# A change to a kernel

A Trainium2 kernel in raw Bass. Each change is traced through the code before it is run; then its result is given, and at the end why.

## The inputs

From the reference program:

~~~python
kernel_name = 'mk_seq_preln_d1_jaxref_r8_62a4be'
~~~

The reference program's inputs, by name, type and shape:

~~~text
L0_attn_hidden_states: float32 [8, 512, 128]
L0_attn_Wq: float32 [128, 1024]
L0_attn_Wk: float32 [128, 1024]
L0_attn_Wv: float32 [128, 1024]
L0_attn_Wo: float32 [1024, 128]
L0_attn_rel_bias: float32 [32, 16]
L0_ffn_keys: float32 [16, 128]
L0_ffn_w1: float32 [16, 512, 128]
L0_ffn_b1: float32 [16, 512]
L0_ffn_w2: float32 [16, 128, 512]
L0_ffn_b2: float32 [16, 128]
L0_ffn_rw: float32 [16, 128]
L0_ffn_rb: float32 [16]
~~~

## The kernel

This version passes the check below. Parts that the changes do not touch are left out, as marked.

~~~python
from contextlib import ExitStack
import concourse.bass as bass
from concourse import mybir
F32 = mybir.dt.float32
F32R = mybir.dt.float32r
BF16 = mybir.dt.bfloat16
U32 = mybir.dt.uint32
I32 = mybir.dt.int32
ALU = mybir.AluOpType
ACT = mybir.ActivationFunctionType
AX = mybir.AxisListType
P = 128
DH = 64
TC = 4
TOP = 4
EPS = 1e-5
BIG = 3.0e38
def layer_kernel(nc, x, wq, wk, wv, wo, rel_bias, onehot, ident, expert_no, before_tok, region, home_row, pad,
                 block_no, segs, experts, b2, keys_t, rw_t, rb, out):
    T, D = x.shape
    S = TC * P
    NB = T // S
    LAST = NB - 1
    NCH = T // P
    H = wq.shape[1] // DH
    NPR = H // 2
    NE = rb.shape[1]
    F = experts.shape[2] * P // (P + D + 1)
    FC = F // P
    NBUCKET = rel_bias.shape[0]
    ROLL = 2 * S
    STRIP = S + (TC - 1) * P
    NEAR = 3 * P
    FAR = (STRIP - NEAR) // 2
    VW = 2 * P
    TILES = 2 * TC
    CHUNKS = NPR * TILES
    VISITS = NPR * TC
    BK = P // TC
    BC = 2
    BLK = BC * P
    REGION = T + BLK
    UN = 8
    NBLK = (T * TOP + NE * (BLK - 1)) // BLK
    NTAB = -(-NBLK // UN) * UN
    REST = (NBLK - 1) // UN
    END = NBLK - REST * UN
    EARLY = 4 * UN
    FULL = NB - 2
    assert EARLY <= (FULL * S * TOP - NE * (BLK - 1)) // BLK
    NLATE = NTAB - EARLY
    PEEL = 3 * UN
    LEAD = 4
    LAG = 2
    BCH = 512 // BLK
    W2, B1, B2 = F, 2 * F, 2 * F + FC
    EW = B2 + D
    SUMS = TOP * TC
    YB = 2
    JOIN = NBLK - (NB - 2) * TOP
    LD_EX = NE * 2 * 16
    LD_R = 9 * 16
    SLOT, SHIFT = REGION // BLK, BLK.bit_length() - 1
    assert REGION % BLK == 0
    with ExitStack() as ctx:
        def sb(name, shape, dt=F32, stack=ctx):
            return stack.enter_context(nc.sbuf_tensor(name, shape, dt))
        def sem(name):
            return ctx.enter_context(nc.semaphore(name))
# ... lines 70 to 116 left out
        PROBS = 2 * TC * S
        AHEAD = max(0, NE * EW - (H - 2) * STRIP)
# ... lines 119 to 121 left out
        params = shared[:, 0:NE * EW]
# ... lines 123 to 148 left out
        roll_dram = nc.dram_tensor("roll_dram", [H, ROLL], F32, kind="Internal").ap()
        pt_dram = nc.dram_tensor("pt_dram", [2, 2, P, TC, TC * 2 * BK], F32, kind="Internal").ap()
        xs_dram = nc.dram_tensor("xs_dram", [NE * REGION + BLK, D + 1], F32, kind="Internal").ap()
        y_dram = nc.dram_tensor("y_dram", [TOP * T, D], F32, kind="Internal").ap()
        y_rows = y_dram.rearrange("(n p k c) d -> n p k c d", p=P, k=TOP, c=TC)
        banks = [ctx.enter_context(nc.psum_tensor(f"bank{n}", [P, 512], F32)) for n in range(8)]
        ps_s, ps_t, ps_a, ps_o = banks[0:4], banks[4:6], banks[6], banks[7]
# ... lines 156 to 170 left out
        c_rdy, c_cp, o_rdy, res_rdy = (sem(n) for n in ("c_rdy", "c_cp", "o_rdy", "res_rdy"))
# ... lines 172 to 183 left out
        xbt_hi = sb("xbt_hi", [P, 2, BLK], F32R)
        xbt_lo = sb("xbt_lo", [P, 2, BLK], F32R)
        w1_hi = sb("w1_hi", [P, 2, F], F32R)
        w1_lo = sb("w1_lo", [P, 2, F], F32R)
        xb = sb("xb", [P, UN, BC, D + 1])
        home = sb("home", [P, UN, BC], I32)
        act_h = sb("act_h", [P, 2, FC, BLK])
        yb = sb("yb", [P, UN, BC, D])
        warm = sb("warm", [P, TC])
        pad_sb = sb("pad_sb", [P, BC * (D + 1)])
        pad_at = sb("pad_at", [1, NE], I32)
        yk = shared[:, NE * EW:NE * EW + YB * TOP * S].rearrange("p (a k c d) -> p a k c d", k=TOP, c=TC, d=D)
        ps_xt, ps_y, ps_h = banks[0], banks[1], (banks[2:4], banks[4:6])
        def hidden_bank(q, f):
            return ps_h[q % 2][f // BCH][:, f % BCH * BLK:(f % BCH + 1) * BLK]
        ld_pad = sem("ld_pad")
        pad_rdy, pads_sent = sem("pad_rdy"), sem("pads_sent")
        ld_xb = [sem(f"ld_xb{j}") for j in range(UN)]
        xbt_rdy, xbhi_rdy, xblo_rdy, w1hi_rdy, w1lo_rdy = (sem(n) for n in (
            "xbt_rdy", "xbhi_rdy", "xblo_rdy", "w1hi_rdy", "w1lo_rdy"))
        hh_rdy, gelu_rdy = sem("hh_rdy"), sem("gelu_rdy")
        y_mm, home_rdy, yb_rdy = sem("y_mm"), sem("home_rdy"), sem("yb_rdy")
        y_sent = [sem(f"y_sent{j}") for j in range(UN)]
        ld_y = [[sem(f"ld_y{a}_{k}") for k in range(TOP)] for a in range(YB)]
        summed = sem("summed")
        st_out = sem("st_out")
        FIRST, OTHERS = slice(0, VW), slice(VW, H * DH)
        def far_strips(a, first, end):
            return strips[:, first:end, a * (FAR + NEAR):a * (FAR + NEAR) + FAR]
        def far_bias(a, first, end):
            return far_sb[:, a, first:end].unsqueeze(2).broadcast_to([P, end - first, FAR])
        def pair_after(b, i, k):
            return divmod(b * NPR + i + k, NPR)
        def before(b, i, k):
            return divmod(b * NPR + i - k, NPR)
        def score_bank(v, hh):
            return ps_s[(2 * v + hh) % 4]
        def route_bank(n):
            return ps_a if n == LAST else ps_t[1]
        def run_steps(step, drain):
            for b in range(NB):
                for i in range(NPR):
                    step(b, i)
            drain()
        def exists(b):
            return b >= 0
        def goes_on(b):
            return b <= LAST
        def route_act(act, n, stage_no):
            if stage_no == 0:
                act.wait_ge(xt2_rdy, n + 1)
                act.activation(xt[:], route_bank(n)[:], ACT.Copy).then_inc(xcp_rdy, 1)
            else:
                act.wait_ge(diff_rdy, n + 1)
                act.activation(ev[:], diff[:], ACT.Exp).then_inc(ev_rdy, 1)
        def route_pe(pe, n, stage_no):
            to = route_bank(n)
            if stage_no == 0:
                pe.wait_ge(xn2, (n + 1) * TC)
                for c in range(TC):
                    mm = pe.transpose(to[:, c * P:(c + 1) * P], copies[:, c, 0, 0:D], idn[:])
                mm.then_inc(xt2_rdy, 1)
            elif stage_no == 1:
                pe.wait_ge(xcp_rdy, n + 1)
                for c in range(TC):
                    mm = pe.matmul(to[:, c * NE:(c + 1) * NE], xt[:, c * P:(c + 1) * P], rk[:], start=True, stop=True)
                mm.then_inc(l_rdy, 1)
            else:
                pe.wait_ge(mask_rdy, n + 1)
                pe.matmul(to[:, 0:TC * NE], before_bf[:], mask[:].rearrange("p c e -> p (c e)"),
                          start=True, stop=False, skip_group_check=True)
                for c in range(TC):
                    mm = pe.matmul(to[:, (c + 1) * NE:(TC + 1) * NE], ones_bf[:],
                                   mask[:, c:c + 1, :].broadcast_to([P, TC - c, NE]),
                                   start=False, stop=True, skip_group_check=True)
                mm.then_inc(rank_rdy, 1)
        SCATTERS = TC * TOP
        SENT = SCATTERS // 2 * 16
        def route_pool(pool, n, stage_no):
            if stage_no == "rstd":
                if n:
                    for parity in range(2):
                        pool.wait_ge(sent[parity], n * SENT)
                    pool.nop(nofuse=True)
                pool.wait_ge(ve2, n + 1)
                pool.tensor_tensor(rstd[:, 1], var_eps[:, 1], minus_half[:], ALU.pow).then_inc(rstd2, 1)
            elif stage_no == "copy":
                if n == 0:
                    pool.wait_ge(ld_r, LD_R)
                pool.wait_ge(xn2, (n + 1) * TC)
                pool.nop(nofuse=True)
                pool.tensor_copy(copies[:, :, 1, 0:D], copies[:, :, 0, 0:D]).then_inc(copy_rdy, 1)
                pool.tensor_copy(copies[:, :, :, D], home_sb[:, bass.ds(n * TC, TC), 0:2]).then_inc(copy_rdy, 1)
            else:
                k, c = stage_no // TC, stage_no % TC
                if stage_no == 0:
                    pool.wait_ge(copy_rdy, n * 4 + 2)
                    pool.wait_ge(slot_rdy, n + 1)
                    pool.nop(nofuse=True)
                if k >= 2 and c == 0:
                    pool.wait_ge(sent[k % 2], n * SENT + SENT // 2)
                    pool.nop(nofuse=True)
                    pool.tensor_copy(copies[:, :, k % 2, D:D + 1], home_sb[:, bass.ds(n * TC, TC), k:k + 1])\
                        .then_inc(copy_rdy, 1)
                    pool.wait_ge(copy_rdy, n * 4 + k + 1)
                    pool.nop(nofuse=True)
                pool.indirect_dma_start(xs_dram, bass.IndirectOffsetOnAxis(
                    ap=slot[:, c * TOP + k:c * TOP + k + 1], axis=0), copies[:, c, k % 2, :], None).then_inc(sent[k % 2], 16)
        def moments_of(dve, n, q, stage_no, st, mv, ve):
            if stage_no == 0:
                for c in range(TC):
                    dve.bn_stats(stats[:, q, c, :], x_all[:, bass.ds(n * TC + c, 1), :]).then_inc(st, 1)
            elif stage_no == 1:
                dve.wait_ge(st, (n + 1) * TC)
                dve.nop(nofuse=True)
                for c in range(TC):
                    dve.bn_aggr(moments[:, q, c, :], stats[:, q, c, :]).then_inc(mv, 1)
            else:
                dve.wait_ge(mv, (n + 1) * TC)
                dve.tensor_scalar(var_eps[:, q], moments[:, q, :, 1], EPS, None, ALU.add).then_inc(ve, 1)
        def normalise(dve, n, q, to, ready, done):
            dve.wait_ge(ready, n + 1)
            for c in range(TC):
                dve.tensor_scalar(to[:, c, :], x_all[:, bass.ds(n * TC + c, 1), :], moments[:, q, c, 0:1],
                                  rstd[:, q, c:c + 1], ALU.subtract, ALU.mult).then_inc(done, 1)
        def route_dve(dve, n, stage_no):
            if stage_no == 0:
                dve.wait_ge(res_rdy, n + 1)
                dve.nop(nofuse=True)
            if stage_no < 3:
# ... lines 314 to 316 left out
            elif stage_no == 4:
                dve.wait_ge(l_rdy, n + 1)
                dve.tensor_tensor(lg[:], route_bank(n)[:, 0:TC * NE].rearrange("p (c e) -> p c e", e=NE),
                                  lconst[:].unsqueeze(1).broadcast_to([P, TC, NE]), ALU.add).then_inc(lg_rdy, 1)
            elif stage_no == 5:
                dve.wait_ge(lg_rdy, n + 1)
# ... lines 323 to 339 left out
            elif stage_no == 9:
                dve.wait_ge(pick_rdy, n + 1)
                with nc.allow_low_precision(reason="zeros and ones, exact"):
                    dve.tensor_reduce(mask[:], picked[:].rearrange("p c k e -> p c e k"), AX.X, ALU.add).then_inc(mask_rdy, 1)
            elif stage_no == 10:
                dve.wait_ge(ev_rdy, n + 1)
# ... lines 346 to 371 left out
        ROUTE_STAGES = 17
        caps = picked[:].rearrange("p c k e -> p (c k e)")[:, 0:FULL * NE]
        def plan_of(part):
            groups, blocks = (FULL, slice(0, EARLY)) if part == 0 else (NB, slice(EARLY, NTAB))
            return groups, groups * NE, blocks, blocks.stop - blocks.start, 0 if part else 1
        def plan_pe(pe, part, bank, stage_no):
            groups, q, blocks, nb, cap = plan_of(part)
            if stage_no == 0:
                pe.wait_ge(carry_rdy, groups)
                if cap:
                    pe.wait_ge(caps_rdy, 1)
                for a in range(2):
                    mm = pe.matmul(bank[0:q, a:a + 1], hist[:, 1 - a:1 - a + groups, :].rearrange("p g e -> p (g e)"),
                                   idn[:, 0:1], start=True, stop=True)
                if cap:
                    mm = pe.matmul(bank[0:q, 2:3], caps, idn[:, 0:1], start=True, stop=True)
                mm.then_inc(plan_mm[part], 1)
            elif stage_no == 1:
                pe.wait_ge(planned[part], 5)
                pe.matmul(bank[0:q, 3:4], before_bf[0:q, 0:q], count[0:q, :], start=True, stop=True).then_inc(plan_mm[part], 1)
            else:
                pe.wait_ge(planned[part], 12)
                pe.matmul(bank[0:1, 64:64 + nb], segs_sb[0:q, 4:5], within[0:q, 0:nb], start=True, stop=True)
                pe.matmul(bank[0:1, 128:128 + nb], ones[0:q, 0:1], row_of[0:q, 0:nb], start=True, stop=True)\
                    .then_inc(plan_mm[part], 1)
        def plan_dve(dve, part, bank, stage_no):
            groups, q, blocks, nb, cap = plan_of(part)
            now = planned[part]
            if stage_no == "caps":
                dve.wait_ge(carry_rdy, groups)
                dve.tensor_copy(caps.rearrange("p (g e) -> p g e", e=NE), hist[:, groups:groups + 1, :].broadcast_to([P, groups, NE]))\
                    .then_inc(caps_rdy, 1)
            elif stage_no == 0:
                dve.wait_ge(plan_mm[part], 1)
                dve.scalar_tensor_tensor(fill[0:q, 0:2 + cap], bank[0:q, 0:2 + cap], 0.0, segs_sb[0:q, 0:2 + cap], ALU.add, ALU.add)\
                    .then_inc(now, 1)
                dve.wait_ge(now, 1)
                dve.tensor_scalar(fill[0:q, 0:2 + cap], fill[0:q, 0:2 + cap], SHIFT, None, ALU.logical_shift_right).then_inc(now, 1)
                dve.wait_ge(now, 2)
                dve.tensor_copy(level[0:q, 0:2 + cap], fill[0:q, 0:2 + cap]).then_inc(now, 1)
            elif stage_no == 1:
                dve.wait_ge(now, 3)
                if cap:
                    dve.tensor_scalar(level[0:q, 0:2], level[0:q, 0:2], level[0:q, 2:3], None, ALU.min).then_inc(now, 1)
                else:
                    dve.tensor_tensor(level[:, 1:2], level[:, 1:2], done[:, 0:1], ALU.subtract).then_inc(now, 1)
                dve.wait_ge(now, 4)
                with nc.allow_low_precision(reason="small whole numbers, exact"):
                    dve.tensor_tensor(count[0:q, :], level[0:q, 0:1], level[0:q, 1:2], ALU.subtract).then_inc(now, 1)
                dve.tensor_tensor(start[0:q, :], level[0:q, 1:2], segs_sb[0:q, 3:4], ALU.add).then_inc(now, 1)
            elif stage_no == 2:
                dve.wait_ge(plan_mm[part], 2)
                dve.tensor_copy(first[0:q, :], bank[0:q, 3:4]).then_inc(now, 1)
                dve.tensor_tensor(ends[0:q, :], bank[0:q, 3:4], count[0:q, :], ALU.add).then_inc(now, 1)
                dve.wait_ge(now, 6)
                dve.tensor_tensor(base[0:q, :], start[0:q, :], bank[0:q, 3:4], ALU.subtract).then_inc(now, 1)
            elif stage_no == 3:
                dve.wait_ge(now, 9)
                dve.tensor_scalar(within[0:q, 0:nb], blkno_sb[0:q, 0:nb], first[0:q, :], None, ALU.is_ge).then_inc(now, 1)
                dve.wait_ge(now, 10)
                dve.scalar_tensor_tensor(within[0:q, 0:nb], blkno_sb[0:q, 0:nb], ends[0:q, :], within[0:q, 0:nb],
                                         ALU.is_lt, ALU.mult).then_inc(now, 1)
                dve.wait_ge(now, 11)
                dve.scalar_tensor_tensor(row_of[0:q, 0:nb], blkno_sb[0:q, 0:nb], base[0:q, :], within[0:q, 0:nb],
                                         ALU.add, ALU.mult).then_inc(now, 1)
            elif stage_no == 4:
                dve.wait_ge(plan_mm[part], 3)
                dve.tensor_copy(par_at[:, blocks], bank[0:1, 64:64 + nb]).then_inc(at_rdy, 1)
                dve.tensor_scalar(row_at[:, blocks], bank[0:1, 128:128 + nb], float(BLK), float(NE * REGION), ALU.mult, ALU.add)\
                    .then_inc(at_rdy, 1)
            else:
                dve.wait_ge(no_done, 1)
                dve.tensor_scalar(done[0:q, 1:2], ends[0:q, :], float(EARLY), None, ALU.min).then_inc(now, 1)
                dve.wait_ge(now, 13)
                dve.scalar_tensor_tensor(done[0:q, 0:1], first[0:q, :], float(EARLY), done[0:q, 1:2], ALU.min, ALU.subtract)\
                    .then_inc(now, 1)
        PLAN_DVE = {(LAST, 0): (1,), (LAST, 1): (3,)}
        PLAN_DVE_LATE = {(LAST - 1, NPR - 2): ("caps",), (LAST - 1, NPR - 1): (0,), (LAST, 0): (2,), (LAST, 1): (4,), (LAST, 2): (5,)}
        PLAN_PE = {(LAST - 1, NPR - 1): 0, (LAST, 0): 1, (LAST, 1): 2}
        ROUTE_DVE = {2: (0, 1, 2), 3: (3,), 4: (7, 8, 9), 5: (15, 16)}
        ROUTE_DVE_LATE = {3: (4, 5, 6), 4: (13, 14), 5: (10, 11, 12)}
        ROUTE_PE = {3: 0}
        ROUTE_PE_MID = {3: 1, 4: 2}
        ROUTE_ACT = {3: 0, 5: 1}
        ROUTE_POOL = {(2, 2): ("rstd",), (3, 2): ("copy",)}
        SCATTER_AT = [(5, 0), (5, 1)] + [(i, v) for i in (6, 7, 8, 9) for v in range(3)] + [(10, 0), (10, 1)]
        LAST_SCATTERS = [(i, v) for i in (5, 6) for v in range(TC)] + [(7, 0)]
        assert len(SCATTER_AT) == SCATTERS and NPR == 8
        def scatters_at(b, i, v):
            if 0 <= b - 2 < LAST - 1 and (i + NPR, v) in SCATTER_AT:
                yield b - 2, SCATTER_AT.index((i + NPR, v))
            if 0 <= b - 1 < LAST - 1 and (i, v) in SCATTER_AT:
                yield b - 1, SCATTER_AT.index((i, v))
            if b == LAST and (i, v) in LAST_SCATTERS:
                yield LAST - 1, LAST_SCATTERS.index((i, v))
        def starts(m, lag):
            return not isinstance(m, int) or m >= lag
        def load_at(eng, regs, table, it):
            for q in range(0, UN if regs else 0, 4):
                eng.load(regs[LAG + q:LAG + q + 4], table[0:1, bass.ds(it * UN + q, 4)])
        def run_blocks(eng, step, drain, made, regs=None, table=None, rest=None, looped=REST):
            def keep():
                for j in range(LAG if regs else 0):
                    eng.reg_mov(regs[j], regs[UN + j])
            def load(it):
                load_at(eng, regs, table, it)
            for j in range(made, UN):
                step(j, j)
            for it in range(1, PEEL // UN):
                keep()
                load(it)
                for j in range(UN):
                    step(it * UN + j, j)
            for first, end in ((PEEL // UN, EARLY // UN), (EARLY // UN, looped)):
                if first == EARLY // UN and rest:
                    rest()
                with eng.Fori(first, end) as it:
                    keep()
                    load(it)
                    for j in range(UN):
                        step(it * UN + j, j)
            for it in range(looped, REST):
                keep()
                load(it)
                for j in range(UN):
                    step(it * UN + j, j)
            keep()
            load(REST)
            for j in range(END):
                step(REST * UN + j, j)
            drain()
        TAIL_PE = {6: 0, 7: 1, 9: 2}
        TAIL_ACT = {6: 0, 8: 1}
        TAIL_DVE = {5: (3,), 7: (4, 5, 6), 8: (7, 8, 9), 9: (10, 11, 13, 14), 10: (12, 15, 16)}
        TAIL_POOL = {1: ("rstd",), 3: ("copy",)}
        TAIL_POOL.update({8 + q: (2 * q, 2 * q + 1) for q in range(6)})
        TAIL_POOL.update({14 + q: (12 + q,) for q in range(4)})
        TAIL_PLAN_PE = {11: 0, 14: 1, 17: 2}
        TAIL_PLAN_DVE = {12: 0, 13: 1, 15: 2, 16: 3, 18: 4}
        PADS = 20
        def complete(n):
            return min(NBLK, max(EARLY + NE, (S * TOP * (n + 1) + NE * (BLK - 1)) // BLK))
        assert max(TAIL_POOL) < PEEL
        FETCH_FROM = JOIN + 3
        FETCH = {FETCH_FROM: range(YB)}
        STORE = {JOIN + (n + 1) * TOP + UN: n for n in range(NB) if JOIN + (n + 1) * TOP + UN < NBLK}
        LATE_STORES = len(STORE)
# ... lines 519 to 521 left out
        def _(sp):
# ... lines 523 to 531 left out
            def load_strips(g):
                sp.dma_start(strips[:, g * TC:(g + 1) * TC, FAR:FAR + NEAR],
                             bass.AP(roll_dram.tensor, g * TC * ROLL + FAR, [[1, P], [ROLL, TC], [1, NEAR]]))\
                    .then_inc(ld_strip[g], 16)
            def load_expert(e):
                sp.dma_start(params[:, e * EW:e * EW + B2], experts[e]).then_inc(ld_ex, 16)
                sp.dma_start(params[:, e * EW + B2:(e + 1) * EW], b2[e:e + 1, :].broadcast_to([P, D])).then_inc(ld_ex, 16)
            load_strips(0)
            sp.dma_start(x_all[:, TC:2 * TC, :], x[S:2 * S].rearrange("(n p) d -> p n d", p=P)).then_inc(ld_x1, 16)
            for to, src in ((keys_sb, keys_t), (rw_sb, rw_t), (lrow, rb.broadcast_to([P, NE])), (eno, expert_no), (before_sb, before_tok),
                            (home_sb, home_row.rearrange("p (n k) -> p n k", k=TOP)),
                            (blkno_sb, block_no.broadcast_to([P, NLATE])), (segs_sb, segs)):
                sp.dma_start(to[:], src).then_inc(ld_r, 16)
            sp.dma_start(hist[:, 0, :], region).then_inc(ld_r, 16)
            load_strips(1)
# ... lines 547 to 566 left out
            def free_to(b, i):
                return AHEAD if b < LAST else AHEAD + 2 * STRIP * (i + 1)
            loaded = [0]
            def load_table():
                sp.wait_ge(c_rdy, NB * NPR)
                sp.dma_start(pad_sb[:], pad).then_inc(ld_pad, 16)
                sp.wait_ge(ld_pad, 16)
                sp.dma_start(xs_dram[NE * REGION:NE * REGION + BLK, :].rearrange("(p c) d -> p (c d)", c=BC), pad_sb[:])\
                    .then_inc(ld_pad, 16)
            ends_at = [sp.alloc_register(f"end{e}") for e in range(4)]
            rows = [sp.alloc_register(f"row{j}") for j in range(LAG + UN)]
            def fill_up():
                sp.wait_ge(pad_rdy, 1)
                for e in range(NE):
                    if e % 4 == 0:
                        sp.load(ends_at, pad_at[0:1, e:e + 4])
                    end = sp.snap(ends_at[e % 4], min_val=0, max_val=NE * REGION - BLK)
                    sp.dma_start(xs_dram[bass.ds(end, BLK), :].rearrange("(p c) d -> p (c d)", c=BC), pad_sb[:])\
                        .then_inc(pads_sent, 16)
            def block_rows(m, j):
# ... lines 587 to 593 left out
                row = sp.snap(rows[LAG + j], min_val=0, max_val=NE * REGION)
                sp.dma_start(xb[:, j], xs_dram[bass.ds(row, BLK), :].rearrange("(p c) d -> p c d", c=BC)).then_inc(ld_xb[j], 16)
                if isinstance(m, int):
                    if m in FETCH:
                        for n in FETCH[m]:
                            fetch(n)
                    if m in STORE:
                        store(STORE[m])
                        fetch(STORE[m] + YB)
            def fetch(n):
                if n >= YB:
                    sp.wait_ge(summed, (n - YB + 1) * SUMS)
                for j in range(UN):
                    sp.wait_ge(y_sent[j], BC * 16 * -(-(complete(n) - j) // UN))
                for k in range(TOP):
                    sp.dma_start(yk[:, n % YB, k], y_rows[n, :, k]).then_inc(ld_y[n % YB][k], 16)
            def store(n):
                sp.wait_ge(summed, (n + 1) * SUMS)
                sp.dma_start(out[n * S:(n + 1) * S, :].rearrange("(n p) d -> p n d", p=P),
                             x_all[:, n * TC:(n + 1) * TC, :]).then_inc(st_out, 16)
            def rest():
                sp.wait_ge(at_rdy, 4)
                sp.wait_ge(ld_pad, 32)
                for parity in range(2):
                    sp.wait_ge(sent[parity], NB * SENT)
                sp.wait_ge(pads_sent, NE * 16)
            def first_rows():
                sp.wait_ge(k_rdy, NB * NPR)
                sp.wait_ge(at_rdy, 2)
                for parity in range(2):
                    sp.wait_ge(sent[parity], (LAST - 1) * SENT)
                load_at(sp, rows, row_at, 0)
                for j in range(LEAD - 1):
                    block_rows(j, j)
            def step(b, i):
                turn_weights(b, i)
                n = b * NPR + i + 1
                if 2 <= n < NB:
                    sp.dma_start(x_all[:, n * TC:(n + 1) * TC, :],
                                 x[n * S:(n + 1) * S].rearrange("(n p) d -> p n d", p=P)).then_inc(ld_x, 16)
                if b == LAST:
                    sp.wait_ge(neg_rdy, LAST * CHUNKS + (i + 1) * TILES)
                for _ in range(2 if b == LAST else 1 if b == 1 else 0):
                    if loaded[0] < NE and (loaded[0] + 1) * EW <= free_to(b, i):
                        load_expert(loaded[0])
                        loaded[0] += 1
# ... lines 640 to 642 left out
            for n in range(LATE_STORES, NB):
                store(n)
                if n + YB < NB:
                    fetch(n + YB)
            sp.wait_ge(st_out, 16 * NB)
        @block.gpsimd
        def _(pool):
            pool.memset(minus_half[:], -0.5).then_inc(half_rdy, 1)
            pool.memset(done[:], 0.0).then_inc(no_done, 1)
            pool.memset(ones[:], 1.0).then_inc(one_rdy, 1)
            pool.memset(ones_bf[:], 1.0).then_inc(one_rdy, 1)
            pool.wait_ge(half_rdy, 1)
            def rsqrt(n):
                pool.wait_ge(ve_rdy, n + 1)
                pool.tensor_tensor(rstd[:, 0], var_eps[:, 0], minus_half[:], ALU.pow).then_inc(rstd_rdy, 1)
            def normalise_probs(b, i, v):
                pool.wait_ge(rinv_rdy, b * VISITS + i * TC + v + 1)
                pool.nop(nofuse=True)
                for hh in range(2):
                    tile = prob[:, v, hh, :]
                    pool.tensor_scalar(tile, tile, rinv[:, 2 * v + hh:2 * v + hh + 1], 1.0, ALU.mult, ALU.mult)\
                        .then_inc(norm_rdy, 1)
            def step(b, i):
                for v in range(TC):
                    normalise_probs(b, i, v)
                    if b == 0 and i < NPR // 2:
                        a, h = v % 2, H // 2 + 2 * i + v // 2
                        pool.tensor_copy(far_strips(a, h, h + 1), far_bias(a, h, h + 1)).then_inc(far_late, 1)
                    if (i, v) == (0, 3) and b < LAST:
                        rsqrt(b + 1)
                    for n, q in scatters_at(b, i, v):
                        route_pool(pool, n, q)
                    if exists(b - 1):
                        for stage_no in ROUTE_POOL.get((i, v), ()):
                            route_pool(pool, b - 1, stage_no)
            rsqrt(0)
            pool.wait_ge(far_cp, 1)
            run_steps(step, lambda: None)
            last_row = pool.alloc_register("last_row")
            pool.reg_mov(last_row, TOP * T - 1)
            for q in range(len(LAST_SCATTERS), SCATTERS):
                route_pool(pool, LAST - 1, q)
            def block_out(m, j):
                pool.wait_ge(home_rdy, m + 1)
                pool.wait_ge(yb_rdy, m + 1)
                pool.nop(nofuse=True)
                for c in range(BC):
                    pool.indirect_dma_start(y_dram, bass.IndirectOffsetOnAxis(ap=home[:, j, c:c + 1], axis=0), yb[:, j, c, :],
                                            None, bounds_check=last_row, oob_is_err=False).then_inc(y_sent[j], 16)
                if isinstance(m, int):
                    for q in TAIL_POOL.get(m, ()):
                        route_pool(pool, LAST, q)
            run_blocks(pool, block_out, lambda: None, 0)
        @block.scalar
        def _(act):
            def tokens_hi(n):
                act.wait_ge(xt_rdy, n + 1)
                act.activation(xnt_hi[:], ps_t[1][:], ACT.Copy).then_inc(xhi_rdy, 1)
            def keys_hi(b, i, bank):
                act.wait_ge(k_rdy, b * NPR + i + 1)
                act.activation(k_hi[:, i % 2, :], bank[:], ACT.Copy).then_inc(khi_rdy, 1)
            def queries_hi(b, i, bank):
                act.wait_ge(q_rdy, b * NPR + i + 1)
                act.activation(q_hi[:, i % 2, :], bank[:], ACT.Copy).then_inc(qhi_rdy, 1)
            def values(b, i, bank):
                act.wait_ge(v_rdy, b * NPR + i + 1)
                act.activation(v_sb[:, i // 2 % 2, 2 * (i % 2):2 * (i % 2) + 2, :].rearrange("p c d -> p (c d)"), bank[:],
                               ACT.Copy).then_inc(v_cp, 1)
            def exps(b, i, v, hh):
                n = 2 * v + hh
                act.wait_ge(neg_rdy, b * CHUNKS + TILES * i + n + 1)
                act.activation(prob[:, v, hh, :], prob[:, v, hh, :], ACT.Exp,
                               bias=nmax[:, n:n + 1], scale=-1.0, accum_out=rsum[:, n:n + 1]).then_inc(exp_rdy, 1)
            def weights_t(b, i, v, hh):
                act.wait_ge(t_rdy, (b * NPR + i) * 4 + 2 * (v - 2) + hh + 1)
                act.activation(pt_e[:, hh, :, (v - 2) * P:(v - 1) * P], ps_t[hh][:].rearrange("p (j q) -> p j q", j=TC), ACT.Copy)\
                    .then_inc(pt_cp, 1)
            def context(b, i):
                act.wait_ge(c_rdy, b * NPR + i + 1)
                act.activation(ctxt[:, ::-1], ps_a[:], ACT.Copy).then_inc(c_cp, 1)
            at = [act.alloc_register(f"a_at{j}") for j in range(LAG + UN)]
            def turned_hi(m, q):
                act.wait_ge(xbt_rdy, m + 1)
                act.activation(xbt_hi[:, q % 2, :], ps_xt[:, 0:BLK], ACT.Copy).then_inc(xbhi_rdy, 1)
            def expert_hi(m, q):
                w = act.snap(at[LAG + q], min_val=0, max_val=(NE - 1) * EW)
                act.activation(w1_hi[:, q % 2, :], params[:, bass.ds(w, F)], ACT.Copy).then_inc(w1hi_rdy, 1)
            def gelu(m, q):
                w = act.snap(at[LAG + q], min_val=0, max_val=(NE - 1) * EW)
                for f in range(FC):
                    if f % BCH == 0:
                        act.wait_ge(hh_rdy, m * (FC // BCH) + f // BCH + 1)
                    act.activation(act_h[:, q % 2, f, :], hidden_bank(q, f), ACT.Gelu,
                                   bias=params[:, bass.ds(w + (B1 + f), 1)]).then_inc(gelu_rdy, 1)
            def block_act(m, j):
                turned_hi(m, j)
                expert_hi(m, j)
                if isinstance(m, int) and m in TAIL_ACT:
                    route_act(act, LAST, TAIL_ACT[m])
                if starts(m, 1):
                    gelu(m - 1, j - 1)
            def blocks_end():
                gelu(NBLK - 1, END - 1)
# ... lines 746 to 800 left out
            def weights_hi(n, cols):
                act.activation(w_hi[n][:, cols], stage[n][:, cols], ACT.Copy).then_inc(w_hi_rdy, 1)
# ... lines 803 to 811 left out
            tokens_hi(0)
            act.wait_ge(ld_w[1], 16)
            weights_hi(1, FIRST)
            act.wait_ge(ld_w[2], 16)
            weights_hi(2, FIRST)
            weights_hi(0, OTHERS)
            keys_hi(0, 0, ps_s[2])
            queries_hi(0, 0, ps_o)
            weights_hi(1, OTHERS)
            weights_hi(2, OTHERS)
            run_steps(step, drain)
            run_blocks(act, block_act, blocks_end, LEAD, at, par_at, lambda: act.wait_ge(at_rdy, 4))
        @block.vector
        def _(dve):
            def tokens_lo(n):
                dve.wait_ge(xhi_rdy, n + 1)
                dve.tensor_tensor(xnt_lo[:], ps_t[1][:], xnt_hi[:].bitcast(F32), ALU.subtract).then_inc(xlo_rdy, 1)
            def keys_lo(b, i, bank):
                dve.wait_ge(khi_rdy, b * NPR + i + 1)
                dve.tensor_tensor(k_lo[:, i % 2, :], bank[:], k_hi[:, i % 2, :].bitcast(F32), ALU.subtract).then_inc(klo_rdy, 1)
            def queries_lo(b, i, bank):
                dve.wait_ge(qhi_rdy, b * NPR + i + 1)
                dve.tensor_tensor(q_lo[:, i % 2, :], bank[:], q_hi[:, i % 2, :].bitcast(F32), ALU.subtract).then_inc(qlo_rdy, 1)
            def scores(b, i, v, hh):
                n = 2 * v + hh
# ... lines 837 to 846 left out
                dve.tensor_tensor_reduce(prob[:, v, hh, :], score_bank(v, hh)[:], strips[:, 2 * i + hh, v * P:v * P + S],
                                         -1.0, BIG, ALU.add, ALU.min, nmax[:, n:n + 1]).then_inc(neg_rdy, 1)
            def reciprocal(b, i, v):
                dve.wait_ge(exp_rdy, b * CHUNKS + TILES * i + 2 * v + 2)
                dve.reciprocal(rinv[:, 2 * v:2 * v + 2], rsum[:, 2 * v:2 * v + 2]).then_inc(rinv_rdy, 1)
            def turn_blocks(b, i, v):
                if later_turn(b, i):
                    dve.wait_ge(pt_wr[v], 64 * (b * NPR + i))
                for hh in range(2):
                    dve.wait_ge(norm_rdy, b * CHUNKS + TILES * i + 2 * v + hh + 1)
                    if hh == 0:
                        dve.nop(nofuse=True)
                    dve.transpose(turned[:, v, :, :, hh, :].rearrange("p k j r -> p j k r"),
                                  prob[:, v, hh, :].rearrange("p (j k c) -> p j k c", k=TC, c=BK)).then_inc(tr_rdy, 1)
            def later_turn(b, i):
                return b * NPR + i > 0
            def residual(b):
                dve.wait_ge(o_rdy, b + 1)
                dve.tensor_tensor(x_all[:, bass.ds(b * TC, TC), :], ps_o[:].rearrange("p (c d) -> p c d", c=TC),
                                  x_all[:, bass.ds(b * TC, TC), :], ALU.add).then_inc(res_rdy, 1)
            def routing_constants(part):
                if part == 0:
                    dve.wait_ge(ld_r, LD_R)
                    dve.tensor_copy(before_bf[:], before_sb).then_inc(bf_rdy, 1)
                    dve.tensor_tensor(keys2[:], keys_sb[:], keys_sb[:], ALU.mult).then_inc(k2_rdy, 1)
                    dve.scalar_tensor_tensor(rk[:], keys_sb[:], 2.0, rw_sb[:], ALU.mult, ALU.add).then_inc(rk_rdy, 1)
                else:
                    dve.wait_ge(kk_rdy, 1)
                    dve.tensor_tensor(lconst[:], lrow[:], ps_t[1][:, 0:NE], ALU.subtract).then_inc(lc_rdy, 1)
            def weights_lo(n, cols, order):
                dve.wait_ge(w_hi_rdy, order)
                dve.tensor_tensor(w_lo[n][:, cols], stage[n][:, cols], w_hi[n][:, cols].bitcast(F32), ALU.subtract)\
                    .then_inc(w_lo_rdy, 1)
            def extras(b, i):
# ... lines 881 to 886 left out
                if b < LAST:
                    if (b, i) == (1, 0):
                        dve.wait_ge(ld_x, 16 * (NB - 2))
                    if i == 0 and b:
                        for stage_no in range(3):
# ... lines 892 to 916 left out
            def combine(n, k):
                dve.wait_ge(ld_y[n % YB][k], 16 * (n // YB + 1))
                for c in range(TC):
                    if k:
                        dve.wait_ge(summed, n * SUMS + (k - 1) * TC + c + 1)
                    here = x_all[:, n * TC + c, :]
                    dve.scalar_tensor_tensor(here, yk[:, n % YB, k, c, :], wt[:, n * TC + c, k:k + 1], here,
                                             ALU.mult, ALU.add).then_inc(summed, 1)
            at = [dve.alloc_register(f"v_at{j}") for j in range(LAG + UN)]
            def turned_lo(m, q):
                dve.wait_ge(xbhi_rdy, m + 1)
                dve.tensor_tensor(xbt_lo[:, q % 2, :], ps_xt[:, 0:BLK], xbt_hi[:, q % 2, :].bitcast(F32),
                                  ALU.subtract).then_inc(xblo_rdy, 1)
            def expert_lo(m, q):
                w = dve.snap(at[LAG + q], min_val=0, max_val=(NE - 1) * EW)
                dve.wait_ge(w1hi_rdy, m + 1)
                dve.tensor_tensor(w1_lo[:, q % 2, :], params[:, bass.ds(w, F)], w1_hi[:, q % 2, :].bitcast(F32),
                                  ALU.subtract).then_inc(w1lo_rdy, 1)
            def finish(m, q):
                j = q % UN
                w = dve.snap(at[LAG + q], min_val=0, max_val=(NE - 1) * EW)
                dve.wait_ge(ld_xb[j], 16 * ((m - j) // UN + 1) if isinstance(m, int) else (m - j) * (16 // UN) + 16)
                if not isinstance(m, int) or m >= UN:
                    dve.wait_ge(y_sent[j], (m - j) * (BC * 16 // UN))
                dve.tensor_copy(home[:, j, :], xb[:, j, :, D]).then_inc(home_rdy, 1)
                dve.wait_ge(y_mm, m + 1)
                dve.tensor_tensor(yb[:, j], ps_y[:, 0:BC * D].rearrange("p (c d) -> p c d", d=D),
                                  params[:, bass.ds(w + B2, D)].unsqueeze(1).broadcast_to([P, BC, D]), ALU.add)\
                    .then_inc(yb_rdy, 1)
            def block_dve(m, j):
                turned_lo(m, j)
                expert_lo(m, j)
                if isinstance(m, int):
                    for stage_no in TAIL_DVE.get(m, ()):
                        route_dve(dve, LAST, stage_no)
                    if m == min(TAIL_PLAN_DVE) - 1:
                        dve.wait_ge(carry_rdy, NB)
                        dve.tensor_copy(pad_at[:], hist[0:1, NB, :]).then_inc(pad_rdy, 1)
                    if m in TAIL_PLAN_DVE:
                        plan_dve(dve, 1, ps_o, TAIL_PLAN_DVE[m])
                    if m >= JOIN:
                        combine(*divmod(m - JOIN, TOP))
                if starts(m, LAG):
                    finish(m - LAG, j - LAG)
            def blocks_end():
                finish(NBLK - 2, END - 2)
                finish(NBLK - 1, END - 1)
                for n in range(NB - 2, NB):
                    for k in range(TOP):
                        combine(n, k)
            def step(b, i):
                up = pair_after(b, i, 1)
# ... lines 969 to 1019 left out
        def _(pe):
            def tokens_t(n):
                pe.wait_ge(xn_rdy, (n + 1) * TC)
                for c in range(TC):
                    mm = pe.transpose(ps_t[1][:, c * P:(c + 1) * P], xn[:, c, :], idn[:])
                mm.then_inc(xt_rdy, 1)
            def three(to, a_hi, a_lo, b_hi, b_lo):
                pe.matmul(to, a_lo, b_hi, start=True, stop=False)
                pe.matmul(to, a_hi, b_lo, start=False, stop=False)
                return pe.matmul(to, a_hi, b_hi, start=False, stop=True)
            def project_k(i, bank):
                cols = slice(i * P, (i + 1) * P)
                three(bank[:], w_hi[0][:, cols], w_lo[0][:, cols], xnt_hi[:], xnt_lo[:]).then_inc(k_rdy, 1)
            def project_q(i, bank):
                cols = slice(i * P, (i + 1) * P)
                three(bank[:], w_hi[1][:, cols], w_lo[1][:, cols], xnt_hi[:, ::-1], xnt_lo[:, ::-1]).then_inc(q_rdy, 1)
            def project_v(i, bank):
                cols = slice(i // 2 * VW, (i // 2 + 1) * VW)
                for a in range(2):
                    c = 2 * (i % 2) + a
                    tok = slice(c * P, (c + 1) * P)
                    mm = three(bank[:, a * VW:(a + 1) * VW], xnt_hi[:, tok], xnt_lo[:, tok],
                               w_hi[2][:, cols], w_lo[2][:, cols])
                mm.then_inc(v_rdy, 1)
            def scores(b, i, v):
                done = b * CHUNKS + TILES * i + 2 * v - 2
# ... lines 1046 to 1051 left out
                for m, (q, k) in enumerate(terms):
                    for hh in range(2):
# ... lines 1054 to 1056 left out
                        if m == 2:
                            mm.then_inc(s_rdy, 1)
            def weights_t(b, i, v, hh):
                n = b * NPR + i
                pe.wait_ge(norm_rdy, TILES * n + 2 * v + hh + 1)
                if v == 3:
                    pe.wait_ge(pt_cp, 4 * n + hh + 1)
                elif hh == 0:
                    pe.wait_ge(klo_rdy, min(n + 2, NB * NPR))
                else:
                    aside_taken(b, i)
                for j in range(TC):
                    mm = pe.transpose(ps_t[hh][:, j * P:(j + 1) * P], prob[:, v, hh, j * P:(j + 1) * P], idn[:])
                mm.then_inc(t_rdy, 1)
            def weigh_late(b, i):
                n = b * NPR + i
                pe.wait_ge(pt_cp, 4 * n + 4)
                for j in range(TC):
                    for hh in range(2):
                        col = (i % 2) * P + DH * hh
                        pe.matmul(ps_a[DH * hh:DH * hh + DH, 2 * P:4 * P], v_sb[:, i // 2 % 2, j, col:col + DH],
                                  pt_e[:, hh, j, :], start=(j == 0), stop=(j == TC - 1))
            def weigh_early(b, i):
                n = b * NPR + i
                for v in range(2):
                    pe.wait_ge(pt_rd[v], 16 * (n + 1))
                for j in range(TC):
                    for hh in range(2):
                        col = (i % 2) * P + DH * hh
                        mm = pe.matmul(ps_a[DH * hh:DH * hh + DH, 0:2 * P], v_sb[:, i // 2 % 2, j, col:col + DH],
                                       pt_d[:, :, :, j, hh, :].rearrange("p v a r -> p (v a) r"),
                                       start=(j == 0), stop=(j == TC - 1))
                mm.then_inc(c_rdy, 1)
            def project_out(b, i):
                pe.wait_ge(c_cp, b * NPR + i + 1)
                if i == 0 and exists(b - 1):
                    pe.wait_ge(res_rdy, b)
                for c in range(TC):
                    mm = pe.matmul(ps_o[:, c * D:(c + 1) * D], ctxt[:, c * P:(c + 1) * P], wo_sb[:, i, :],
                                   start=(i == 0 and c == 0), stop=(i == NPR - 1), skip_group_check=True)
                if i == NPR - 1:
                    mm.then_inc(o_rdy, 1)
            def aside(b, i):
                if i in ROUTE_PE and exists(b - 1):
                    pe.wait_ge(pt_cp, 4 * (b * NPR + i))
                    route_pe(pe, b - 1, ROUTE_PE[i])
            def aside_mid(b, i):
                if (b, i) == (0, 1):
                    pe.wait_ge(pt_cp, 4)
                    pe.wait_ge(one_rdy, 2)
                    pe.wait_ge(k2_rdy, 1)
                    pe.matmul(ps_t[1][:, 0:NE], ones[:], keys2[:], start=True, stop=True).then_inc(kk_rdy, 1)
                if i in ROUTE_PE_MID and exists(b - 1):
                    pe.wait_ge(pt_cp, 4 * (b * NPR + i))
# ... lines 1111 to 1133 left out
            def turn(m, q):
                j = q % UN
                if not isinstance(m, int) or m >= 1:
                    pe.wait_ge(xblo_rdy, m)
                pe.wait_ge(ld_xb[j], 16 * (m // UN + 1) if isinstance(m, int) else (m - j) * (16 // UN) + 16)
                for c in range(BC):
                    mm = pe.transpose(ps_xt[:, c * P:(c + 1) * P], xb[:, j, c, 0:D], idn[:])
                mm.then_inc(xbt_rdy, 1)
            def hidden(m, q):
                if not isinstance(m, int) or m >= 2:
                    pe.wait_ge(gelu_rdy, m * FC - FC)
                pe.wait_ge(xblo_rdy, m + 1)
                pe.wait_ge(w1lo_rdy, m + 1)
                hi, lo = xbt_hi[:, q % 2, :], xbt_lo[:, q % 2, :]
                for f in range(FC):
                    to, units = hidden_bank(q, f), slice(f * P, (f + 1) * P)
                    pe.matmul(to, w1_lo[:, q % 2, units], hi, start=True, stop=False)
                    pe.matmul(to, w1_hi[:, q % 2, units], lo, start=False, stop=False)
                    mm = pe.matmul(to, w1_hi[:, q % 2, units], hi, start=False, stop=True)
                    if f % BCH == BCH - 1:
                        mm.then_inc(hh_rdy, 1)
            def second(m, q):
                w = pe.snap(at[LAG + q], min_val=0, max_val=(NE - 1) * EW)
                if not isinstance(m, int) or m >= 1:
                    pe.wait_ge(yb_rdy, m)
                pe.wait_ge(gelu_rdy, m * FC + FC)
                for c in range(BC):
                    for f in range(FC):
                        mm = pe.matmul(ps_y[:, c * D:(c + 1) * D], act_h[:, q % 2, f, c * P:(c + 1) * P],
                                       params[:, bass.ds(w + (W2 + f * D), D)], start=(f == 0), stop=(f == FC - 1))
                mm.then_inc(y_mm, 1)
            def block_pe(m, j):
                turn(m, j)
                if isinstance(m, int) and m in TAIL_PE:
                    if TAIL_PE[m] == 2:
                        pe.wait_ge(lg_rdy, NB)
                    route_pe(pe, LAST, TAIL_PE[m])
                if isinstance(m, int) and m in TAIL_PLAN_PE:
                    if TAIL_PLAN_PE[m] == 0:
                        pe.wait_ge(res_rdy, NB)
                    plan_pe(pe, 1, ps_o, TAIL_PLAN_PE[m])
                if starts(m, 1):
                    hidden(m - 1, j - 1)
                if starts(m, LAG):
                    second(m - LAG, j - LAG)
            def blocks_end():
                hidden(NBLK - 1, END - 1)
                second(NBLK - 2, END - 2)
                second(NBLK - 1, END - 1)
            def step(b, i):
                one, two, up = before(b, i, 1), before(b, i, 2), pair_after(b, i, 1)
                n = b * NPR + i
                if (b, i) == (LAST, NPR - 1):
# ... lines 1187 to 1221 left out
                if exists(one[0]):
# ... lines 1223 to 1225 left out
                    if (b, i) == (LAST, NPR - 1):
                        pe.wait_ge(neg_rdy, NB * CHUNKS - 3)
                        turn(0, 0)
                    weigh_early(*one)
            def drain():
                weights_t(LAST, NPR - 1, 2, 0)
                weights_t(LAST, NPR - 1, 2, 1)
                pe.wait_ge(neg_rdy, NB * CHUNKS)
                pe.wait_ge(ld_ex, LD_EX)
                hidden(0, 0)
# ... lines 1236 to 1249 left out
            for a in range(2):
                pe.matmul(ps_s[a][0:H, :], rb_sb[:], onehot_sb[:, a, :], start=True, stop=True).then_inc(roll_mm, 1)
            for a, m in ((0, 0), (1, ROLL // 2 - 1)):
                mm = pe.matmul(ps_t[0][:, a * H:(a + 1) * H], onehot_sb[:, a, m:m + 1].broadcast_to([NBUCKET, P]), rb_sb[:],
                               start=True, stop=True)
            mm.then_inc(far_mm, 1)
            pe.wait_ge(ld_i, 16)
            tokens_t(0)
# ... lines 1258 to 1266 left out
_INS = ["x", "wq", "wk", "wv", "wo", "rel_bias", "onehot", "ident", "expert_no", "before_tok", "region", "home_row", "pad",
         "block_no", "segs", "experts", "b2", "keys_t", "rw_t", "rb"]
def kernel(**inputs):
# ... lines 1270 to 1275 left out
    B, S, D = hs.shape
    NBUCKET, H = a["L0_attn_rel_bias"].shape
    E, F, _ = a["L0_ffn_w1"].shape
# ... lines 1279 to 1296 left out
    arrays = {
# ... lines 1298 to 1300 left out
        "expert_no": np.tile(np.arange(E, dtype=f32), (128, 1)),
        "before_tok": np.triu(np.ones((128, 128), f32), 1), "region": np.tile(np.arange(E, dtype=f32) * (B * S + 256), (128, 1)),
# ... lines 1303 to 1313 left out
    args = [nc.dram_tensor(f"in_{k}", arrays[k].shape, mybir.dt.from_np(arrays[k].dtype), kind="ExternalInput").ap()
            for k in _INS]
    res = nc.dram_tensor("out_0", (B * S, D), F32, kind="ExternalOutput").ap()
# ... lines 1317 to 1320 left out
~~~

## The check

Each version is built for the chip and then run in the instruction-level simulator with its race detector on. The run must end, and the outputs must be finite and agree with the reference within bounds. A version can fail by a data race, a semaphore race, a deadlock, NaN or inf, wrong values, a read of memory that it has not written, or a refusal by the build. The simulator fills memory that was never written with NaN and refuses most reads of bytes that still belong to an earlier tile.

## Change 1, to the kernel above

~~~diff
--- before.py
+++ after.py
@@ -193,7 +193,9 @@
         pad_sb = sb("pad_sb", [P, BC * (D + 1)])
         pad_at = sb("pad_at", [1, NE], I32)
         yk = shared[:, NE * EW:NE * EW + YB * TOP * S].rearrange("p (a k c d) -> p a k c d", k=TOP, c=TC, d=D)
-        ps_xt, ps_y, ps_h = banks[0], banks[1], (banks[2:4], banks[4:6])
+        ps_xt, ps_h = banks[0], (banks[2:4], banks[4:6])
+        def y_bank(m, q):
+            return banks[1] if q % 2 or (isinstance(m, int) and m == 0) else ps_o
         def hidden_bank(q, f):
             return ps_h[q % 2][f // BCH][:, f % BCH * BLK:(f % BCH + 1) * BLK]
         ld_pad = sem("ld_pad")
@@ -203,6 +205,7 @@
             "xbt_rdy", "xbhi_rdy", "xblo_rdy", "w1hi_rdy", "w1lo_rdy"))
         hh_rdy, gelu_rdy = sem("hh_rdy"), sem("gelu_rdy")
         y_mm, home_rdy, yb_rdy = sem("y_mm"), sem("home_rdy"), sem("yb_rdy")
+        y_half, yb_half = sem("y_half"), sem("yb_half")
         y_sent = [sem(f"y_sent{j}") for j in range(UN)]
         ld_y = [[sem(f"ld_y{a}_{k}") for k in range(TOP)] for a in range(YB)]
         summed = sem("summed")
@@ -605,7 +608,7 @@
                     sp.wait_ge(summed, (n - YB + 1) * SUMS)
                 for j in range(UN):
                     sp.wait_ge(y_sent[j], BC * 16 * -(-(complete(n) - j) // UN))
-                for k in range(TOP):
+                for k in range(0, TOP, 2 if n == NB - 1 else 1):
                     sp.dma_start(yk[:, n % YB, k], y_rows[n, :, k]).then_inc(ld_y[n % YB][k], 16)
             def store(n):
                 sp.wait_ge(summed, (n + 1) * SUMS)
@@ -684,9 +687,14 @@
                 route_pool(pool, LAST - 1, q)
             def block_out(m, j):
                 pool.wait_ge(home_rdy, m + 1)
-                pool.wait_ge(yb_rdy, m + 1)
-                pool.nop(nofuse=True)
+                last = isinstance(m, int) and m == NBLK - 1
+                if not last:
+                    pool.wait_ge(yb_rdy, m + 1)
+                    pool.nop(nofuse=True)
                 for c in range(BC):
+                    if last:
+                        pool.wait_ge(*((yb_half, 1), (yb_rdy, m + 1))[c])
+                        pool.nop(nofuse=True)
                     pool.indirect_dma_start(y_dram, bass.IndirectOffsetOnAxis(ap=home[:, j, c:c + 1], axis=0), yb[:, j, c, :],
                                             None, bounds_check=last_row, oob_is_err=False).then_inc(y_sent[j], 16)
                 if isinstance(m, int):
@@ -821,6 +829,11 @@
             weights_hi(2, OTHERS)
             run_steps(step, drain)
             run_blocks(act, block_act, blocks_end, LEAD, at, par_at, lambda: act.wait_ge(at_rdy, 4))
+            act.wait_ge(summed, (NB - YB) * SUMS)
+            for j in range(UN):
+                act.wait_ge(y_sent[j], BC * 16 * -(-(NBLK - j) // UN))
+            for k in range(1, TOP, 2):
+                act.dma_start(yk[:, (NB - 1) % YB, k], y_rows[NB - 1, :, k]).then_inc(ld_y[(NB - 1) % YB][k], 16)
         @block.vector
         def _(dve):
             def tokens_lo(n):
@@ -939,8 +952,14 @@
                 if not isinstance(m, int) or m >= UN:
                     dve.wait_ge(y_sent[j], (m - j) * (BC * 16 // UN))
                 dve.tensor_copy(home[:, j, :], xb[:, j, :, D]).then_inc(home_rdy, 1)
+                if isinstance(m, int) and m == NBLK - 1:
+                    for c in range(BC):
+                        dve.wait_ge(*((y_half, 1), (y_mm, m + 1))[c])
+                        dve.tensor_tensor(yb[:, j, c, :], (y_bank(m, q), ps_xt)[c][:, c * D:(c + 1) * D], params[:, bass.ds(w + B2, D)],
+                                          ALU.add).then_inc((yb_half, yb_rdy)[c], 1)
+                    return
                 dve.wait_ge(y_mm, m + 1)
-                dve.tensor_tensor(yb[:, j], ps_y[:, 0:BC * D].rearrange("p (c d) -> p c d", d=D),
+                dve.tensor_tensor(yb[:, j], y_bank(m, q)[:, 0:BC * D].rearrange("p (c d) -> p c d", d=D),
                                   params[:, bass.ds(w + B2, D)].unsqueeze(1).broadcast_to([P, BC, D]), ALU.add)\
                     .then_inc(yb_rdy, 1)
             def block_dve(m, j):
@@ -953,7 +972,7 @@
                         dve.wait_ge(carry_rdy, NB)
                         dve.tensor_copy(pad_at[:], hist[0:1, NB, :]).then_inc(pad_rdy, 1)
                     if m in TAIL_PLAN_DVE:
-                        plan_dve(dve, 1, ps_o, TAIL_PLAN_DVE[m])
+                        plan_dve(dve, 1, ps_a, TAIL_PLAN_DVE[m])
                     if m >= JOIN:
                         combine(*divmod(m - JOIN, TOP))
                 if starts(m, LAG):
@@ -1154,13 +1173,18 @@
                         mm.then_inc(hh_rdy, 1)
             def second(m, q):
                 w = pe.snap(at[LAG + q], min_val=0, max_val=(NE - 1) * EW)
+                if isinstance(m, int) and m == 2:
+                    pe.wait_ge(res_rdy, NB)
                 if not isinstance(m, int) or m >= 1:
-                    pe.wait_ge(yb_rdy, m)
+                    pe.wait_ge(yb_rdy, 1 if isinstance(m, int) and m == 1 else m - 1)
                 pe.wait_ge(gelu_rdy, m * FC + FC)
+                to = (y_bank(m, q), ps_xt if isinstance(m, int) and m == NBLK - 1 else y_bank(m, q))
                 for c in range(BC):
                     for f in range(FC):
-                        mm = pe.matmul(ps_y[:, c * D:(c + 1) * D], act_h[:, q % 2, f, c * P:(c + 1) * P],
+                        mm = pe.matmul(to[c][:, c * D:(c + 1) * D], act_h[:, q % 2, f, c * P:(c + 1) * P],
                                        params[:, bass.ds(w + (W2 + f * D), D)], start=(f == 0), stop=(f == FC - 1))
+                    if c == 0 and isinstance(m, int) and m == NBLK - 1:
+                        mm.then_inc(y_half, 1)
                 mm.then_inc(y_mm, 1)
             def block_pe(m, j):
                 turn(m, j)
@@ -1169,9 +1193,7 @@
                         pe.wait_ge(lg_rdy, NB)
                     route_pe(pe, LAST, TAIL_PE[m])
                 if isinstance(m, int) and m in TAIL_PLAN_PE:
-                    if TAIL_PLAN_PE[m] == 0:
-                        pe.wait_ge(res_rdy, NB)
-                    plan_pe(pe, 1, ps_o, TAIL_PLAN_PE[m])
+                    plan_pe(pe, 1, ps_a, TAIL_PLAN_PE[m])
                 if starts(m, 1):
                     hidden(m - 1, j - 1)
                 if starts(m, LAG):
~~~

### Trace

1. The hunks, in order.
- `ps_y` goes; `y_bank(m, q)` gives bank 1 for odd `q` or `m == 0`, else `ps_o` (bank 7).
- New semaphores `y_half`, `yb_half`.
- `fetch(NB-1)` on SP loads only k = 0, 2.
- `block_out`: the last block waits per half.
- ACT gets an epilogue: waits on `summed` and `y_sent`, then two DMAs for k = 1, 3.
- `finish`: the last block is split in two adds, half 1 read from `ps_xt` (bank 0); the others read `y_bank`.
- `block_dve`: plan part 1 moves to `ps_a` (bank 6).
- `second`: a `res_rdy` wait at m = 2, `yb_rdy` relaxed to m - 1, new targets, `y_half`.
- `block_pe`: the plan goes to `ps_a`, and its `res_rdy` wait is removed.

2. Do writer and reader choose the same bank? Both pass `(m - LAG, j - LAG)`. UN = 8 is even, so q and m share parity. m=0: q=-2, bank 1 by the `m == 0` clause. m=1: q=-1, `-1 % 2` is 1, bank 1. m=2: q=0, bank 7. m=3: bank 1. In a `Fori` trip, q runs -2..5, so the choice is static and alternates. The tail `finish(NBLK - 1, END - 1)` and `second(NBLK - 1, END - 1)` agree too.

3. Is each reuse guarded? `second(1)` reuses bank 1 after m=0 and waits `yb_rdy >= 1`, which finish(0) gives. `second(2)` waits `yb_rdy >= 1` and takes bank 7, unused by y so far. `second(3)` waits 2, so finish(1) has read bank 1. A middle trip m=30 waits 29, so finish(28), the last reader of bank 7, is done. m=NBLK-1 waits NBLK-2, covering finish(NBLK-3). The relaxed count is exactly two blocks back.

4. Did the stricter old wait protect anything else? `act_h[q % 2]` is rewritten by `gelu(m)` after `hh_rdy` of hidden(m). PE issues hidden(m) in block m+1, after second(m-2) in block m, and the Trainium skill's TensorE page says MATMULs complete in program order. In `block_act`, `w1_hi` and `xbt_hi` are rewritten behind `xbt_rdy >= m + 1`, from turn(m), which follows hidden(m-2). `home` and `yb` are guarded in `finish` by `y_sent[j]`. None of these used PE's `yb_rdy` wait.

5. Is bank 7 free at m=2? The attention output accumulates there in `project_out`, and `residual(LAST)` reads it, incrementing `res_rdy` to NB. `second(2)` waits `res_rdy >= NB`, so the read is over. m=4 and later follow on the same queue.

6. Can that wait deadlock? It sits in block_pe(4). DVE reaches `finish(2)`, which needs `y_mm >= 3`, in block 4. If `residual(LAST)` came later on DVE than that, the kernel would hang. `TAIL_DVE` starts with stage 3 at m=5, and no entry gives stages 0 to 2 for LAST, so these run before the table, as does the residual that stage 0 waits for. Their exact lines are in the left-out `drain`. Pool also needs `ve2` at NB in block_out(1), through "rstd". The printed tables place residual before DVE block 5; only block 4 itself cannot be read, and it has no `TAIL_DVE` entry. No cycle is visible. On PE the last `project_out` is likewise in left-out code before the loop.

7. Does the plan on bank 6 meet other users? `route_bank(LAST)` is `ps_a`, with PE writes at blocks 6, 7 and 9. DVE reads logits at stage 4 (block 7), and ranks after stage 9. PE plan stage 0 comes in block 11, after `turn(11)`, which needs `xblo_rdy >= 11`, from turned_lo(10). DVE stages 12, 15, 16 come after that in block 10. Could one of them read ranks from bank 6 while PE writes columns 0 and 1? The protecting wait is `pe.wait_ge(carry_rdy, groups)` with groups = NB. The lines that raise `carry_rdy` and read ranks are in the left-out part of `route_dve`.

8. What the tables show for that question: for earlier groups the rank matmul is in `ROUTE_PE_MID` at i=4, and `ROUTE_DVE_LATE` runs (13, 14) at i=4, while (15, 16) wait until i=5. There `ps_t[1]` is shared with the probability transposes, so 13 and 14 look like the pair that empties the bank. In the tail, 13 and 14 are in block 9. If the carry belongs to them and is last, DVE's order plus `carry_rdy` closes the access. It is not provable from printed lines, but no printed line reads ranks from the bank after the carry.

9. Are the plan's own exchanges safe in bank 6? PE stage 1 waits `planned >= 5`, after DVE's read of columns 0:2. DVE stage 2 waits `plan_mm` 2; PE stage 2 waits `planned >= 12`, after three reads of column 3. DVE stage 4 waits `plan_mm` 3. `start=True` clears a zone's bits but never its data, and each output is a single matmul. `context` read bank 6 before `route_pe(LAST, 0)`. Removing `res_rdy` from the plan fits, since bank 7 is no longer touched.

10. The split last block. PE c=0 writes `y_bank`, and its last matmul raises `y_half` to 1. c=1 writes `ps_xt[:, D:2D]`. The earlier contents of bank 0 are from turn(NBLK-1), read by ACT and by `turned_lo`; `hidden(NBLK-1)` has waited `xblo_rdy >= NBLK`, and that DVE op itself waited for ACT's. While DVE reads bank 1 or 7 for half 0, PE writes bank 0: no shared bank. DVE half 1 waits `y_mm >= NBLK` and reads the same columns D:2D. Each add has one PSUM and one SBUF input of [P, D] and an SBUF output, which is legal.

11. Pool: c=0 waits `yb_half >= 1`, c=1 waits `yb_rdy >= NBLK`; `yb_rdy` gets one increment for this block, keeping the count. `home_rdy` is awaited first. The first DMA reads `yb[:, j, 0]` while DVE writes `yb[:, j, 1]`: disjoint. `y_sent[j]` still gets 32.

12. The ACT loads. SP's `fetch(NB-1)` waits `summed >= (NB-2)*SUMS`; ACT waits `(NB - YB) * SUMS`, the same number. `complete(NB-1)` is NBLK, so the `y_sent` totals match. Does `ld_y[slot][k]` mix increments? Group NB-3's load was awaited by combine(NB-3), which finished before `summed` reached that value, so its 16 landed earlier. combine(NB-1) waits the unchanged total. DVE does combine(NB-3, 3) in block NBLK-1, independent of these DMAs, so ACT is released. A DMA from ACT is legal HWDGE without cast. SP's k step of 2 and ACT's `range(1, TOP, 2)` cover all four, once each.

13. Two more semaphores are a small addition, though the total cannot be formed. `ps_y` has no remaining printed use.

14. The riskiest new access is PE's plan write into bank 6 at block 11 against DVE's rank reads; `pe.wait_ge(carry_rdy, groups)` closes it, assuming the ranks are read by the carry stage. Next is the early `res_rdy` wait at m=2. Neither shows a fault in the printed lines, so the forecast is a pass, with a PSUM race as the main alternative.

Verdict before the run: it passes the check (chance of passing: 83 in 100).

### Result

The version passed the check. It also gave the right result on a Trainium2 chip.

## Why change 1 passed

A near version failed with a data race:

~~~text
PsumBankConflict: PSUM bank conflict (core 0): DVE READ(bank7) and the earlier PE WRITE(bank7) both use PSUM bank 7, partitions 0-31, and nothing orders them: the earlier instruction is PE instruction #6498 and engine DVE is only synchronized with PE instructions through #6494.
Prior Instruction I-22880 :  PE Matmult out=[dt.float32@bank7_set+128:[[512, 128], [1, 128]]] in=[dt.float32@shared_set:R[PE_tmp_22874][[24384, 128], [1, 128]], dt.float32@act_h_set+896:[[2048, 128], [1, 128]]] start_tensor_calc=False stop_tensor_calc=True tile_size=(128, 128) tile_position=(0, 0)  update:S[y_mm]++1
[cut]
~~~

From that version to this one:

~~~diff
--- before.py
+++ after.py
@@ -956,5 +956,5 @@
                     for c in range(BC):
                         dve.wait_ge(*((y_half, 1), (y_mm, m + 1))[c])
-                        dve.tensor_tensor(yb[:, j, c, :], y_bank(m, q)[:, c * D:(c + 1) * D], params[:, bass.ds(w + B2, D)],
+                        dve.tensor_tensor(yb[:, j, c, :], (y_bank(m, q), ps_xt)[c][:, c * D:(c + 1) * D], params[:, bass.ds(w + B2, D)],
                                           ALU.add).then_inc((yb_half, yb_rdy)[c], 1)
                     return
@@ -1179,8 +1179,8 @@
                     pe.wait_ge(yb_rdy, 1 if isinstance(m, int) and m == 1 else m - 1)
                 pe.wait_ge(gelu_rdy, m * FC + FC)
-                to = y_bank(m, q)
+                to = (y_bank(m, q), ps_xt if isinstance(m, int) and m == NBLK - 1 else y_bank(m, q))
                 for c in range(BC):
                     for f in range(FC):
-                        mm = pe.matmul(to[:, c * D:(c + 1) * D], act_h[:, q % 2, f, c * P:(c + 1) * P],
+                        mm = pe.matmul(to[c][:, c * D:(c + 1) * D], act_h[:, q % 2, f, c * P:(c + 1) * P],
                                        params[:, bass.ds(w + (W2 + f * D), D)], start=(f == 0), stop=(f == FC - 1))
                     if c == 0 and isinstance(m, int) and m == NBLK - 1:
~~~

The place that breaks most easily is the last block, where half 0 is handed over early. PE raises `y_half` after the c = 0 matmuls and at once goes on to the c = 1 matmuls, while DVE, released by `y_half`, reads the c = 0 result. Here c = 1 goes to `ps_xt` (bank 0) by `to = (y_bank(m, q), ps_xt if isinstance(m, int) and m == NBLK - 1 else y_bank(m, q))`, and DVE reads the same choice through `(y_bank(m, q), ps_xt)[c]`. Bank 0 is free by then: `hidden` has waited `xblo_rdy` at `m + 1`, so the last transposed block has been read.

In the near version both halves lay in `y_bank`. The message shows DVE reading bank 7 against PE's write at `bank7_set+128` with `update:S[y_mm]++1`: the final c = 1 matmul. DVE was synchronised only through #6494, four instructions before #6498, likely the c = 0 matmul that raised `y_half`. The columns are disjoint, but the bank is one.

The rule is in the message and in the PSUM skill page: two engines may not use one bank and quadrant unordered, whatever the addresses.

Elsewhere, from m = 2 on, `yb_rdy` at m - 1 suffices because `y_bank` alternates, and `pe.wait_ge(res_rdy, NB)` at m == 2 keeps the first bank 7 write behind the residual's read.

The trace in hindsight. The forecast was right, and step 10 decided it: "While DVE reads bank 1 or 7 for half 0, PE writes bank 0: no shared bank" is the very hazard of the near version. Step 14, however, ranked the plan on bank 6 as riskiest and not this access.
Step 2 gives wrong values of q: `finish` and `second` get `(m - LAG, j - LAG)` and the first trip has j equal to m, so m = 0, 1 and 2 come with q = 0, 1 and 2, and q = -2 and -1 belong to m = 6 and 7 of each eight. The parities, and so the banks it names, are unchanged: m = 0 needs the `m == 0` clause because q = 0 is even. 
Steps 5 and 6 rested partly on left-out lines, among them those of `drain`, for where the last residual runs. Steps 7 and 8 rested on left-out `route_dve` lines and guessed that stages 13 and 14 end the rank reads. The pass settles for the simulator that block 4 does not deadlock and that the plan in bank 6 meets no unordered reader; the chip run shows a right result.

To carry over. When a matmul result is handed to another engine in halves, check that the half still being written lies in a different PSUM bank (or quadrant) from the half being read; disjoint columns are not enough.
